# A change to a kernel

A Trainium2 kernel in raw Bass. Each change is traced through the code before it is run; then its result is given, and at the end why.

## The inputs

The reference program's inputs, by name, type and shape:

~~~text
L0_attn_X: float32 [8, 512, 256]
L0_attn_Wq: float32 [256, 1024]
L0_attn_Wk: float32 [256, 256]
L0_attn_Wv: float32 [256, 256]
L0_attn_Wpost: float32 [1024, 256]
L0_ffn_gate_w: float32 [64, 256]
L0_ffn_gate_bias: float32 [64]
L0_ffn_w_gate: float32 [64, 256, 128]
L0_ffn_w_up: float32 [64, 256, 128]
L0_ffn_w_down: float32 [64, 128, 256]
L1_attn_ln_g: float32 [256]
L1_attn_ln_b: float32 [256]
L1_attn_W_in: float32 [1024, 256]
L1_attn_W_x: float32 [96, 512]
L1_attn_W_dt: float32 [512, 64]
L1_attn_b_dt: float32 [512]
L1_attn_W_out: float32 [256, 512]
L1_attn_conv_w: float32 [512, 1, 4]
L1_attn_conv_b: float32 [512]
L1_attn_A_log: float32 [512, 16]
L1_attn_D_param: float32 [512]
L1_attn_alpha: float32 [1]
L1_ffn_W_in: float32 [2040, 256]
L1_ffn_b_in: float32 [2040]
L1_ffn_W_out: float32 [256, 2040]
~~~

## The kernel

This version passes the check below. Parts that the changes do not touch are left out, as marked.

~~~python
import concourse.bass as bass
from concourse import mybir
from contextlib import ExitStack
import numpy as np
NB, SEQ, DM = 8, 512, 256
P = 128
TILES = SEQ // P
NT = NB * TILES
KC = DM // P
HEADS, GROUPS, HD = 16, 4, 64
HPG = HEADS // GROUPS
EXPERTS, EG, TOPG, TOPK, CAP = 64, 8, 4, 8, 256
EPG = EXPERTS // EG
SLOTS = EXPERTS * CAP
ROUTE_SCALE = 2.5
DI, DS, DTR, DCONV = 512, 16, 64, 4
CB = DI // P
TREES, DEPTH = 8, 7
NODES = 2 ** (DEPTH + 1) - 1
INNER = 2 ** DEPTH - 1
HALF_STATES = DS // 2
# ... lines 22 to 37 stand in the diff
class Gate:
    def __init__(self, engine):
        self.engine, self.seen = engine, {}
    def wait_ge(self, sem, value):
        if value > self.seen.get(sem.name, 0):
            self.engine.wait_ge(sem, value)
            self.seen[sem.name] = value
class Parts:
# ... lines 46 to 53 left out
    def att_post(self, b, i): pass
    def att_s(self, b, i): pass
    def route(self, part, j): pass
    def scatter(self, part): pass
# ... lines 58 to 67 stand in the diff
    def tree_fetch(self, b): pass
    def tree_a(self, b, r): pass
    def tree_b(self, b, r): pass
    def tree_o(self, b): pass
# ... lines 72 to 88 left out
ATT_STEPS = HEADS * TILES
SSM_STEPS = 2 * CB * HALF_STATES
def in_order(E):
    def attention(b):
# ... lines 93 to 100 left out
        for n in range(ATT_STEPS + LAG_AV):
            E.att_step(b, n)
            yield 2.0
        for i in range(TILES):
            E.att_post(b, i)
            yield 3.5
            E.att_s(b, i)
    def routing(part):
# ... lines 109 to 120 stand in the diff
            E.exp_step(n)
# ... lines 122 to 132 stand in the diff
        yield 2.0
    def trees(b):
        E.tree_begin(b)
        yield 2.0
# ... lines 137 to 182 left out
    def run(g):
        for _ in g:
            pass
    def together(leader, *others):
        owed = [0.0] * len(others)
        for cost in leader:
            for j, (steps, share) in enumerate(others):
                owed[j] += share * cost
                while owed[j] > 0:
                    took = next(steps, None)
                    if took is None:
                        break
                    owed[j] -= took
# ... lines 196 to 207 left out
    def chain(*gens):
        for g in gens:
            yield from g
# ... lines 211 to 218 left out
    for part in range(PARTS):
        together(routing(part), (first, ATTENTION_PER_ROUTING))
        E.scatter(part)
    E.a_const()
    run(first)
# ... lines 224 to 232 stand in the diff
        layer, tree = mamba(b), trees(b)
        following = combine(b + 1) if b + 1 < NB else iter(())
        next(tree)
# ... lines 236 to 242 left out
def build_program(nc, X, Wq, Wk, Wv, Wpost, gateT, gate_bias, w_gate, w_up, w_down, ln_gb, WinT, WxT, WdtT,
# ... lines 244 to 246 left out
    ALU, ACT, AX = mybir.AluOpType, mybir.ActivationFunctionType, mybir.AxisListType
    ctx = ExitStack()
    def sem(name):
        return ctx.enter_context(nc.semaphore(name))
    def sems(name, n):
# ... lines 252 to 258 stand in the diff
    tri_sb, ones_sb = sb("tri_sb", [P, P], bf16), sb("ones_sb", [P, P], bf16)
    path_sb = sb("path_sb", [P, 2 * P], bf16)
    need_sb = sb("need_sb", [P, 2])
    ffn_b_sb = sb("ffn_b_sb", [P, 2 * TREES])
    ln_gb_sb = sb("ln_gb_sb", [P, 2, KC])
    chan_sb = sb("chan_sb", [P, CB, DCONV + 3])
# ... lines 265 to 268 left out
    Wk_sb = sb("Wk_sb", [P, KC, GROUPS * 2 * HD])
    Wv_sb = sb("Wv_sb", [P, KC, GROUPS * HD])
    Wpost_sb = sb("Wpost_sb", [P, HEADS // 2, DM])
    WinT_sb = sb("WinT_sb", [P, KC, 2 * DI])
    WxT_sb = sb("WxT_sb", [P, CB, DTR + 2 * DS])
    WdtT_sb = sb("WdtT_sb", [DTR, DI])
# ... lines 275 to 281 stand in the diff
    Qst = sb("Qst", [P, RING_Q, SEQ], f32r)
    V_sb = sb("V_sb", [P, TILES, GROUPS * HD])
    Pr = sb("Pr", [P, RING_P, SEQ])
# ... lines 285 to 292 stand in the diff
    rst = sb("rst", [P, TILES])
    g1 = sb("g1", [P, 2, TILES, DM])
    lnm = sb("lnm", [P, 2, 4, TILES])
    tree_in = [v.rearrange("p (b c) -> p b c", c=P) for v in (V_sb[:, 0, :], V_sb[:, 1, :], xaT[:, 0, 0:DM], xaT[:, 0, DM:SEQ])]
    tree_out = [V_sb[:, 2, :], V_sb[:, 3, :], xaT[:, 1, 0:DM], xaT[:, 1, DM:SEQ]]
    arena = sb("arena", [P, ARENA])
    at = [0]
    def part_of_arena(name, *dims, base=None):
        n = int(np.prod(dims))
        if base is not None:
            at[0] = base
        v = arena[:, at[0]:at[0] + n]
        if len(dims) == 2:
            v = v.rearrange("p (a b) -> p a b", b=dims[1])
        elif len(dims) == 3:
            v = v.rearrange("p (a b c) -> p a b c", b=dims[1], c=dims[2])
        at[0] += n
        assert at[0] <= ARENA, (name, at[0])
        return v
    hT = part_of_arena("hT", KC, SEQ, base=0)
    dt_sb, u_sb, y_sb = part_of_arena("dt", CB, SEQ), part_of_arena("u", CB, SEQ), part_of_arena("y", CB, SEQ)
    BC = part_of_arena("BC", HALF_STATES, 2, SEQ)
    dA, st_sb = part_of_arena("dA", RING_DA, SEQ), part_of_arena("st", RING_S, SEQ)
    slots_bc = BC.rearrange("p a b s -> p (a b) s")
# ... lines 317 to 338 stand in the diff
    xT1 = AT[:, 0:KC, :]
# ... lines 340 to 346 stand in the diff
    MY = MB
    def broadcast(src, n):
        return bass.AP(src.tensor, src.offset, [[0, P], [1, n]])
    def wide(src, dims):
        return bass.AP(src.tensor, src.offset, [list(src.ap[0])] + [list(d) for d in dims])
    def whole(v):
        return v.rearrange("p a b -> p (a b)")
    x_in = sems("x_in", NB)
# ... lines 355 to 361 stand in the diff
        return b
    def stats_x1(b):
        return NB + 2 * b
    def stats_ssm(b):
        return NB + 2 * b + 1
    first_norm, first_tr, first_xT, first_logits, first_scores = (sem("first_" + n) for n in ("norm", "tr", "xT", "logits", "scores"))
    x_att = sems("x_att", 2)
    (att_norm, att_tr, att_xT, att_vmm, att_v, att_proj, att_khi, att_klo, att_qhi, att_qlo, att_scored, att_max, att_exp, att_inv,
# ... lines 370 to 383 stand in the diff
    bc_in = sems("bc_in", HALF_STATES)
    (bc_out, ssm_norm, ssm_tr, ssm_h, ssm_in, ssm_conv, ssm_xs, ssm_xdmm, ssm_xd, ssm_dtmm, ssm_abs, ssm_max, ssm_skip, ssm_soft, ssm_dt, ssm_u,
     ssm_decay, ssm_input, ssm_scan, ssm_c_pool, ssm_c_dve, ssm_pair, ssm_sum, ssm_y, ssm_resmm, ssm_res, ssm_gated, ssm_outmm, ssm_fin) = (
         sem(n if n == "bc_out" else "ssm_" + n) for n in (
# ... lines 388 to 412 left out
    def _(sp):
        w = Gate(sp)
        def load_x(b):
            sp.dma_start(xn_all[:, b * TILES:(b + 1) * TILES, :], X[b].rearrange("(t p) d -> p t d", p=P)).then_inc(x_in[b], 16)
        class Sync(Parts):
            def loads(self):
                load_x(0)
                sp.dma_start(gw_sb, gateT.rearrange("(c p) e -> p c e", p=P)).then_inc(w_first, 16)
                sp.dma_start(bias_sb, broadcast(gate_bias, EXPERTS)).then_inc(w_first, 16)
                sp.dma_start(base_sb, broadcast(slot_base, EXPERTS)).then_inc(w_first, 16)
                sp.dma_start(glt_sb.rearrange("p a b -> p (a b)"), broadcast(glt, EG * EG)).then_inc(w_first, 16)
# ... lines 424 to 427 left out
                    load_x(b)
                w.wait_ge(dve_zero, 1)
                for i in range(N_ZERO):
# ... lines 431 to 444 stand in the diff
            def exp_begin(self):
                for n in range(RING_E):
                    self.fetch(n)
            def exp_step(self, n):
                if LAG_NARROW <= n < EXPERTS + LAG_NARROW - RING_E:
# ... lines 450 to 456 stand in the diff
                w.wait_ge(att_vmm, 2 * attended(b))
                w.wait_ge(tree_proj, 2 * TREES * b)
                if kind == "in":
# ... lines 460 to 503 left out
            def ssm_store(self, b):
                w.wait_ge(ssm_fin, 4 * TILES * (b + 1))
                sp.dma_start(out[b].rearrange("(t p) d -> p t d", p=P), x1[:, b % 2, :, :]).then_inc(stored[b % 2], 16)
            def end(self):
                for i in range(2):
                    w.wait_ge(stored[i], 16 * NB // 2)
# ... lines 510 to 513 left out
    def _(act):
        w = Gate(act)
        class Scalar(Parts):
# ... lines 517 to 523 left out
            def first(self, b):
                for c in range(KC):
                    w.wait_ge(first_tr, 2 * b + c + 1)
# ... lines 527 to 533 stand in the diff
                act.dma_start(WdtT_sb[:, :], WdtT).then_inc(w_ssm, 16)
            def a_const(self):
                w.wait_ge(w_small, W_SMALL)
                act.activation(A_sb[:, :, :], A_sb[:, :, :], ACT.Exp).then_inc(a_exp, 1)
            def att_begin(self, b):
                for c in range(KC):
# ... lines 540 to 544 left out
                    act.copy(xaT[:, c, :], bank[2 + c][:, :]).then_inc(att_xT, 1)
            def att_v(self, b, i):
                if i % 2:
                    w.wait_ge(att_vmm, 2 * b + i // 2 + 1)
                    act.copy(V_sb[:, i - 1:i + 1, :].rearrange("p a b -> p (a b)"), bank[2 + i // 2][:, :]).then_inc(att_v, 1)
            def high(self, b, kind, which):
                order, use = proj_use(b, kind, which)
                w.wait_ge(att_proj, use + 1)
                if kind == "k":
                    w.wait_ge(att_scored, HPG * TILES * (GROUPS * b + which - 1))
                    act.activation(Kst[:, which % 2, 0, :], bank[PROJ][:, :], ACT.Copy, scale=HD ** -0.5).then_inc(att_khi, 1)
# ... lines 556 to 567 left out
            def att_step(self, b, n):
# ... lines 569 to 579 left out
                if 0 <= m < ATT_STEPS and m % NORM_TURN == 0:
                    w.wait_ge(att_inv, b * ATT_STEPS + m + 1)
                    act.activation(Pr[:, m % RING_P, :], Pr[:, m % RING_P, :], ACT.Identity,
                                   scale=rowinv[:, m % RING_STAT:m % RING_STAT + 1]).then_inc(att_p_act, 1)
                m = n - LAG_T
                if 0 <= m < ATT_STEPS:
                    w.wait_ge(att_turned, b * ATT_STEPS + m + 1)
                    w.wait_ge(att_av, b * ATT_STEPS + m - RING_P + 1 if m >= RING_P else b * ATT_STEPS)
                    act.copy(PT[:, m % RING_P, :, :].rearrange("p a b -> p (a b)"), bank[PROBT][:, :]).then_inc(att_pt, 1)
                m = n - LAG_AV
                if m >= 0 and m % (2 * TILES) == 2 * TILES - 1:
# ... lines 591 to 594 left out
                    act.copy(AT[:, m // (2 * TILES), :], bank[AV][:, :]).then_inc(att_at, 1)
            def exp_step(self, n):
                n -= LAG_WIDEN
                if 0 <= n < EXPERTS:
                    w.wait_ge(exp_wide, n + 1)
                    w.wait_ge(exp_hidden, n - 1)
                    act.activation(sg[:, n % 2, :], bank[MB][:, 0:CAP], ACT.Silu).then_inc(exp_gated, 1)
                n -= LAG_NARROW - LAG_WIDEN
# ... lines 603 to 614 stand in the diff
                    w.wait_ge(att_postmm, TILES * attended(b))
                    w.wait_ge(tree_turn, 2 * b)
                    act.copy(xT1[:, c, :], bank[2 + c][:, :]).then_inc(tree_xT, 1)
            def tree_a(self, b, r):
                if r == TREES:
                    return
                for half, m in enumerate((INNER, P)):
# ... lines 622 to 624 left out
                    act.activation(act_sb[0:m, k, :], bank[half][0:m, :], ACT.Silu,
                                   bias=ffn_b_sb[0:m, 2 * r + half:2 * r + half + 1]).then_inc(tree_act, 1)
            def tree_o(self, b):
                w.wait_ge(tree_proj, 2 * TREES * (b + 1))
                for c in range(KC):
                    act.copy(oT[:, c, :], bank[3 + c][:, :]).then_inc(tree_oT, 1)
            def tree_g(self, b):
                for j in range(2):
                    w.wait_ge(tree_turn, 2 * b + j + 1)
                    w.wait_ge(stored[b % 2], 16 * (b // 2))
                    act.activation(g1[:, b % 2, 2 * j:2 * j + 2, :].rearrange("p a b -> p (a b)"), bank[j][:, :], ACT.Silu).then_inc(tree_g1, 1)
            def ssm_h(self, b):
                for c in range(KC):
                    w.wait_ge(ssm_tr, 2 * b + c + 1)
                    w.wait_ge(ssm_outmm, TILES * b)
                    w.wait_ge(exp_y, EXPERTS)
                    act.activation(hT[:, c, :], bank[MA + c][:, :], ACT.Identity, scale=ln_gb_sb[:, 0, c:c + 1],
                                   bias=ln_gb_sb[:, 1, c:c + 1]).then_inc(ssm_h, 1)
            def ssm_xs(self, b):
                w.wait_ge(ssm_conv, DCONV * CB * (b + 1))
                w.wait_ge(ssm_tr, 2 * b + 2)
                for cb in range(CB):
                    act.activation(xs[:, cb, :], y_sb[:, cb, :], ACT.Silu).then_inc(ssm_xs, 1)
            def ssm_xd(self, b):
                w.wait_ge(ssm_xdmm, b + 1)
                act.copy(xd[0:DTR + 2 * DS, :], bank[MA][0:DTR + 2 * DS, :]).then_inc(ssm_xd, 1)
            def ssm_dt(self, b, cb):
                w.wait_ge(ssm_dtmm, CB * b + cb + 1)
                act.activation(soft[:, cb, :], bank[(MA, MB)[cb % 2]][:, :], ACT.Abs, bias=chan_sb[:, cb, DCONV + 1:DCONV + 2]).then_inc(ssm_abs, 1)
            def ssm_soft(self, b):
                w.wait_ge(ssm_abs, CB * (b + 1))
                act.activation(whole(soft), whole(soft), ACT.Exp, scale=-1.0).then_inc(ssm_soft, 1)
                w.wait_ge(ssm_soft, 2 * b + 1)
                act.activation(whole(soft), whole(soft), ACT.Ln, bias=1.0).then_inc(ssm_soft, 1)
            def ssm_step(self, b, k):
# ... lines 660 to 666 left out
                act.activation(dA[:, k % RING_DA, :], dt_sb[:, cb, :], ACT.Exp, scale=A_sb[:, cb, s:s + 1]).then_inc(ssm_decay, 1)
            def ssm_silu(self, b, pair):
# ... lines 669 to 672 left out
                for cb in (2 * pair, 2 * pair + 1):
                    act.activation(res_sb[:, cb, :], bank[(MA, MB)[cb % 2]][:, :], ACT.Silu).then_inc(ssm_res, 1)
# ... lines 675 to 679 left out
    def _(dve):
        w = Gate(dve)
        steps = [0]
        def statistics(call, src, mean_of, inv_of):
# ... lines 684 to 692 left out
            dve.tensor_scalar(rst[:, :], bag[:, :, 1], EPS, None, ALU.add).then_inc(dve_stats, 1)
# ... lines 694 to 698 left out
        ROWS = ROUTE_TILES * EG
        T = ROUTE_TILES
        small = g1.rearrange("p a b c -> p (a b c)")
# ... lines 702 to 705 left out
        class Vector(Parts):
            def loads(self):
                dve.memset(zrows, 0.0).then_inc(dve_zero, 1)
# ... lines 709 to 719 left out
            def a_const(self):
                w.wait_ge(a_exp, 1)
                dve.tensor_scalar(A_sb[:, :, :], A_sb[:, :, :], -1.0, None, ALU.mult).then_inc(a_ok, 1)
# ... lines 723 to 726 left out
            def low(self, b, kind, which):
                if kind == "k":
                    w.wait_ge(att_khi, GROUPS * b + which + 1)
                    dve.scalar_tensor_tensor(Kst[:, which % 2, 1, :], bank[PROJ][:, :], HD ** -0.5, Kst[:, which % 2, 0, :].bitcast(fp32),
                                             ALU.mult, ALU.subtract).then_inc(att_klo, 1)
# ... lines 732 to 740 left out
            def att_step(self, b, n):
# ... lines 742 to 744 left out
                if 0 <= m < ATT_STEPS:
                    w.wait_ge(att_scored, b * ATT_STEPS + m + 1)
                    w.wait_ge(att_p_act, (b * ATT_STEPS + m - 1) // NORM_TURN)
                    dve.tensor_reduce(negmax[:, m % RING_STAT:m % RING_STAT + 1], bank[m % 3][:, :], AX.X, ALU.max, negate=True).then_inc(att_max, 1)
                m = n - LAG_NORM
                if 0 <= m < ATT_STEPS:
                    q4, r = m % RING_STAT, m % RING_P
                    w.wait_ge(att_exp, b * ATT_STEPS + m + 1)
                    dve.reciprocal(rowinv[:, q4:q4 + 1], rowsum[:, q4:q4 + 1]).then_inc(att_inv, 1)
                    if m % NORM_TURN:
                        w.wait_ge(att_inv, b * ATT_STEPS + m + 1)
                        dve.tensor_scalar(Pr[:, r, :], Pr[:, r, :], rowinv[:, q4:q4 + 1], None, ALU.mult).then_inc(att_p_dve, 1)
            def att_s(self, b, i):
                w.wait_ge(att_postmm, TILES * b + i + 1)
                dve.tensor_tensor(s_sb[:, b % 2, i, :], bank[2 + i % 2][:, 0:DM], s_sb[:, b % 2, i, :], ALU.add).then_inc(att_s, 1)
            def step(self, ins):
                ins.then_inc(routed, 1)
                steps[0] += 1
            def last_step(self):
# ... lines 764 to 770 stand in the diff
                K8 = narrow[5].rearrange("p (a b) -> p a b", b=TOPK)
                carry = [small[:, carry_at + (part + i) * EXPERTS:carry_at + (part + i + 1) * EXPERTS] for i in range(2)]
                G8 = "p a (g k) -> p (a g) k"
                sfc4, R14 = sfc.rearrange(G8, k=EPG), R1.rearrange(G8, k=EPG)
                gj = wide(gsum, [[EG, T], [0, EG], [1, EG]])
                gi = wide(gsum, [[EG, T], [1, EG], [0, EG]])
                r4 = "p a (i j) -> p a i j"
                sel_b = R3.rearrange(flat)[:, 0:T * EXPERTS // 2].bitcast(bf16)
                sel3 = sel_b.rearrange("p (a b) -> p a b", b=EXPERTS)
                tot = sfc.rearrange(flat).rearrange("p (b a) -> p a b", a=T)
                keep = R2.rearrange(flat)
                pre = x1.rearrange("p a b c -> p (a b c)")[:, part * T * EXPERTS:(part + 1) * T * EXPERTS]
                by_tile = pre.rearrange("p (b a) -> p a b", a=T)
                self.last_step()
# ... lines 785 to 791 stand in the diff
                    self.step(dve.tensor_tensor(R14, sfc4, wide(m1, [[1, ROWS], [0, EPG]]), ALU.is_equal))
                    self.last_step()
                    self.step(dve.tensor_reduce(n1, R14, AX.X, ALU.add))
                elif j == 1:
                    self.step(dve.scalar_tensor_tensor(R1, R1, -BIG, sfc, ALU.mult, ALU.add))
                    self.last_step()
# ... lines 798 to 820 left out
                elif j == 4:
                    for t in range(T):
                        ins = dve.max(K8[:, t, :], sfc[:, t, :])
                    self.step(ins)
                    self.last_step()
                    for t in range(T):
                        ins = dve.match_replace(R1[:, t, :], K8[:, t, :], sfc[:, t, :], -3.4e38)
                    self.step(ins)
# ... lines 829 to 834 stand in the diff
                    dve.tensor_copy(tot, bank[7].rearrange("p (a b) -> p a b", b=EXPERTS)).then_inc(route_copied, 1)
                    self.step(dve.memset(keep, 1.0))
                    self.last_step()
                    if part == 0:
                        dve.memset(carry[0], 0.0)
                    self.step(dve.memset(keep.rearrange("p (b a) -> p b a", a=T)[:, :, 0:1], 0.0))
                    self.last_step()
                    w.wait_ge(route_copied, 2 * part + 2)
                    self.step(dve.tensor_tensor_scan(pre, keep, sfc.rearrange(flat), 0.0, ALU.mult, ALU.add))
                    self.last_step()
                    dve.tensor_tensor(carry[1], carry[0], by_tile[:, T - 1, :], ALU.add).then_inc(routed, 1)
# ... lines 846 to 848 left out
                elif j == 6:
# ... lines 850 to 858 left out
                    for t in range(T):
                        ins = dve.max(K8[:, t, :], R1[:, t, :])
                    self.step(ins)
                else:
                    idx = m1.rearrange("p (a b) -> p a b", b=TOPK)
                    self.step(dve.tensor_scalar(idx, K8, 0.0, GONE, ALU.is_equal, ALU.mult))
                    self.last_step()
# ... lines 866 to 904 stand in the diff
                    w.wait_ge(exp_wide, n - 1)
                    dve.tensor_copy(xeT[:, n % 2, :, :].rearrange("p a b -> p (a b)"), bank[MA][:, :]).then_inc(exp_xT, 1)
                n -= LAG_WIDEN
                if 0 <= n < EXPERTS:
                    w.wait_ge(exp_gated, n + 1)
# ... lines 910 to 941 stand in the diff
                w.wait_ge(pool_rsqrt, stats_x1(b) + 1)
                w.wait_ge(tree_tr, 2 * b)
                w.wait_ge(ssm_norm, b)
                normalise(xn1, x1[:, b % 2], lnm[:, b % 2, 0, :], lnm[:, b % 2, 1, :]).then_inc(x1_norm, 1)
            def tree_a(self, b, r):
# ... lines 947 to 949 left out
                if r < TREES:
# ... lines 951 to 953 left out
                    dve.tensor_scalar(dec_sb[0:INNER, r % 2, :], bank[0][0:INNER, :], ffn_b_sb[0:INNER, 2 * r:2 * r + 1], 0.0,
                                      ALU.add, ALU.is_gt).then_inc(tree_dec, 1)
            def mask(self, b, r, half):
# ... lines 957 to 962 left out
                dve.scalar_tensor_tensor(masked[k][0:m, :], bank[2][0:m, :], need_sb[0:m, half:half + 1], act_sb[0:m, k, :],
                                         ALU.is_ge, ALU.mult).then_inc(tree_mask, 1)
            def ssm_stats(self, b):
                w.wait_ge(x1_norm, b + 1)
# ... lines 967 to 969 left out
                w.wait_ge(pool_rsqrt, stats_ssm(b) + 1)
                self.arena_free(b)
                normalise(z_sb, xn1, lnm[:, b % 2, 2, :], lnm[:, b % 2, 3, :]).then_inc(ssm_norm, 1)
# ... lines 973 to 979 stand in the diff
                    w.wait_ge(ssm_outmm, TILES * b)
                    w.wait_ge(ssm_fin, 4 * TILES * b)
                    w.wait_ge(ssm_input, SSM_STEPS * b)
                    w.wait_ge(ssm_c_pool, SSM_STEPS // 2 * min(b, NB - 2))
            def ssm_in(self, b, cb):
                bk = (MA, MB)[cb % 2]
                at = DCONV * (CB * b + cb)
                w.wait_ge(ssm_in, CB * b + cb + 1)
                dve.tensor_scalar(y_sb[:, cb, :], bank[bk][:, :], chan_sb[:, cb, DCONV - 1:DCONV], chan_sb[:, cb, DCONV:DCONV + 1],
                                  ALU.mult, ALU.add).then_inc(ssm_conv, 1)
                for j in range(1, DCONV):
                    w.wait_ge(ssm_conv, at + j)
                    dve.scalar_tensor_tensor(y_sb[:, cb, j:], bank[bk][:, 0:SEQ - j], chan_sb[:, cb, DCONV - 1 - j:DCONV - j],
                                             y_sb[:, cb, j:], ALU.mult, ALU.add).then_inc(ssm_conv, 1)
            def ssm_dt(self, b, cb):
                w.wait_ge(ssm_abs, CB * b + cb + 1)
                dve.tensor_scalar(dt_sb[:, cb, :], bank[(MA, MB)[cb % 2]][:, :], chan_sb[:, cb, DCONV + 1:DCONV + 2], 0.0,
                                  ALU.add, ALU.max).then_inc(ssm_max, 1)
                w.wait_ge(ssm_xs, CB * (b + 1))
                dve.tensor_scalar(y_sb[:, cb, :], xs[:, cb, :], chan_sb[:, cb, DCONV + 2:DCONV + 3], None, ALU.mult).then_inc(ssm_skip, 1)
            def ssm_u(self, b):
                w.wait_ge(ssm_max, CB * (b + 1))
                w.wait_ge(ssm_soft, 2 * b + 2)
                dve.tensor_tensor(whole(dt_sb), whole(dt_sb), whole(soft), ALU.add).then_inc(ssm_dt, 1)
                w.wait_ge(ssm_dt, b + 1)
                dve.tensor_tensor(whole(u_sb), whole(dt_sb), whole(xs), ALU.mult).then_inc(ssm_u, 1)
            def ssm_step(self, b, k):
                m = k - LAG_SCAN
                if 0 <= m < SSM_STEPS:
# ... lines 1009 to 1011 left out
                    dve.tensor_tensor_scan(v, dA[:, m % RING_DA, :], v, 0.0, ALU.mult, ALU.add).then_inc(ssm_scan, 1)
                m = k - LAG_C
                if 0 <= m < SSM_STEPS:
                    n = m % HALF_STATES
                    rnd = m // (CB * HALF_STATES)
                    if n % 2 or tensor_idle(b):
# ... lines 1018 to 1020 left out
                        dve.tensor_tensor(v, v, BC[:, n, 1, :], ALU.mult).then_inc(ssm_c_dve, 1)
                m = k - LAG_ADD
                if 0 <= m < SSM_STEPS and m % 2 and not tensor_idle(b):
# ... lines 1024 to 1026 left out
                    dve.tensor_tensor(v, v, st_sb[:, m % RING_S, :], ALU.add).then_inc(ssm_pair, 1)
                m = k - LAG_S
                if m >= 0 and m % HALF_STATES == HALF_STATES - 1:
# ... lines 1030 to 1034 left out
                    dve.tensor_tensor(y_sb[:, cb, :], bank[MY][:, :], y_sb[:, cb, :], ALU.add).then_inc(ssm_y, 1)
            def ssm_gate(self, b):
                w.wait_ge(ssm_res, CB * (b + 1))
                w.wait_ge(ssm_y, 2 * CB * (b + 1))
                dve.tensor_tensor(whole(y_sb), whole(y_sb), whole(res_sb), ALU.mult).then_inc(ssm_gated, 1)
            def ssm_out(self, b, i):
                fin, bk, sl = fin_sb[:, i, :], (MA, MB)[i % 2], b % 2
                at = 4 * (TILES * b + i)
                w.wait_ge(ssm_input, SSM_STEPS * (b + 1))
                w.wait_ge(ssm_c_pool, SSM_STEPS // 2 * min(b + 1, NB - 2))
                dve.tensor_scalar(fin, x1[:, sl, i, :], lnm[:, sl, 0, i:i + 1], lnm[:, sl, 1, i:i + 1], ALU.subtract, ALU.mult).then_inc(ssm_fin, 1)
                w.wait_ge(ssm_outmm, TILES * b + i + 1)
                w.wait_ge(ssm_fin, at + 1)
                w.wait_ge(w_small, W_SMALL)
                dve.scalar_tensor_tensor(fin, bank[bk][:, 0:DM], alpha_sb[:, 0:1], fin, ALU.mult, ALU.add).then_inc(ssm_fin, 1)
                w.wait_ge(ssm_fin, at + 2)
                w.wait_ge(tree_g1, 2 * (b + 1))
                dve.tensor_tensor(fin, fin, g1[:, sl, i, :], ALU.mult).then_inc(ssm_fin, 1)
                w.wait_ge(ssm_fin, at + 3)
                dve.tensor_tensor(x1[:, sl, i, :], x1[:, sl, i, :], fin, ALU.add).then_inc(ssm_fin, 1)
        in_order(Vector())
    @block.gpsimd
    def _(pool):
# ... lines 1058 to 1062 left out
        class Pool(Parts):
# ... lines 1064 to 1071 left out
                rsqrt(stats_first(b), stats0[:, b * TILES:(b + 1) * TILES, 1])
            def scatter(self, part):
                w.wait_ge(route_idx, part + 1)
                w.wait_ge(zeroed, 16 * N_ZERO)
# ... lines 1076 to 1094 stand in the diff
                rsqrt(stats_ssm(b), lnm[:, b % 2, 3, :])
            def ssm_step(self, b, k):
                if k < SSM_STEPS:
                    rnd, cb, n = ssm_place(k)
# ... lines 1099 to 1109 left out
                    pool.tensor_tensor(st_sb[:, k % RING_S, :], u_sb[:, cb, :], BC[:, n, 0, :], ALU.mult).then_inc(ssm_input, 1)
                m = k - LAG_C
                if 0 <= m < SSM_STEPS and m % 2 == 0 and not tensor_idle(b):
# ... lines 1113 to 1115 left out
                    pool.tensor_tensor(v, v, BC[:, n, 1, :], ALU.mult).then_inc(ssm_c_pool, 1)
        in_order(Pool())
    @block.tensor
    def _(pe):
# ... lines 1120 to 1126 left out
        class Tensor(Parts):
            def first(self, b):
# ... lines 1129 to 1134 left out
                w.wait_ge(first_scores, b - 1)
# ... lines 1136 to 1157 left out
            def product(self, b, kind, which):
                order, use = proj_use(b, kind, which)
                ks = [i for i in range(use % len(order)) if order[i][0] == "k"]
                w.wait_ge(first_scores, NB)
                w.wait_ge(att_klo, GROUPS * b + len(ks))
                w.wait_ge(att_qlo, HEADS * b + 2 * (use % len(order) - len(ks)))
                for c in range(KC):
                    weight = (Wk_sb if kind == "k" else Wq_sb)[:, c, which * P:(which + 1) * P]
# ... lines 1166 to 1170 left out
            def att_step(self, b, n):
# ... lines 1172 to 1189 left out
                if 0 <= m < ATT_STEPS:
                    r = m % RING_P
                    place = b * ATT_STEPS + m
                    if m % NORM_TURN:
                        w.wait_ge(att_p_dve, (NORM_TURN - 1) * (place // NORM_TURN) + m % NORM_TURN)
                    else:
                        w.wait_ge(att_p_act, place // NORM_TURN + 1)
                    w.wait_ge(att_v, 2 * (b + 1))
                    w.wait_ge(att_pt, place)
# ... lines 1199 to 1213 left out
            def att_post(self, b, i):
# ... lines 1215 to 1218 left out
                for p in range(HEADS // 2):
                    ins = pe.matmul(bank[bk][:, 0:DM], AT[:, p, i * P:(i + 1) * P], Wpost_sb[:, p, :], start=(p == 0), stop=(p == HEADS // 2 - 1))
                ins.then_inc(att_postmm, 1)
# ... lines 1222 to 1228 stand in the diff
                w.wait_ge(route_copied, 2 * part)
                for i, weight in enumerate((tri_sb, ones_sb)):
                    pe.matmul(bank[6 + i][:, :], weight[:, :], sel_b, start=True, stop=True).then_inc(route_pos, 1)
            def exp_step(self, n):
                if n < EXPERTS:
                    r = n % RING_E
                    w.wait_ge(xe_in[r], 16 * (n // RING_E + 1))
                    w.wait_ge(route_copied, 2 * PARTS)
                    w.wait_ge(exp_xT, n)
                    w.wait_ge(exp_y, n - 2)
# ... lines 1239 to 1241 left out
                    ins.then_inc(exp_turn, 1)
                n -= LAG_WIDEN
                if 0 <= n < EXPERTS:
                    r = n % RING_E
                    w.wait_ge(exp_xT, n + 1)
                    w.wait_ge(we_in[r], 48 * (n // RING_E + 1))
                    w.wait_ge(exp_hidden, n)
                    for j in range(2):
                        weight = we[:, r, j, :].rearrange("p (c i) -> p c i", c=KC)
# ... lines 1251 to 1254 left out
                if 0 <= n < EXPERTS:
# ... lines 1256 to 1258 left out
                    w.wait_ge(exp_y, n)
                    for s in range(2):
                        ins = pe.matmul(bank[MA][:, s * DM:(s + 1) * DM], he[:, n % 2, s * P:(s + 1) * P], we[:, r, 2, :], start=True, stop=True)
                    ins.then_inc(exp_narrow, 1)
            def tree_begin(self, b):
                w.wait_ge(x1_norm, b + 1)
# ... lines 1265 to 1318 left out
            def ssm_h(self, b):
                w.wait_ge(ssm_norm, b + 1)
                w.wait_ge(exp_y, EXPERTS)
# ... lines 1322 to 1338 left out
            def ssm_dt(self, b, cb):
# ... lines 1340 to 1343 left out
                pe.matmul(bank[(MA, MB)[cb % 2]][:, :], WdtT_sb[:, cb * P:(cb + 1) * P], xd[0:DTR, :], start=True, stop=True).then_inc(ssm_dtmm, 1)
# ... lines 1345 to 1397 left out
    before = np.tril(np.ones((EG, EG), f), -1)
# ... lines 1399 to 1419 left out
~~~

## The check

Each version is built for the chip and then run in the instruction-level simulator with its race detector on. The run must end, and the outputs must be finite and agree with the reference within bounds. A version can fail by a data race, a semaphore race, a deadlock, NaN or inf, wrong values, a read of memory that it has not written, or a refusal by the build. The simulator fills memory that was never written with NaN and refuses most reads of bytes that still belong to an earlier tile.

## Change 1, to the kernel above

~~~diff
--- before.py
+++ after.py
@@ -22,16 +22,16 @@
 EPS = 1e-5
 ROUTE_TILES = SEQ // EXPERTS
 PARTS = NT // ROUTE_TILES
+ROW = DM + EXPERTS
 RING_Q, RING_P, RING_STAT = 3, 3, 4
 LAG_MAX, LAG_EXP, LAG_NORM, LAG_T, LAG_AV = 1, 2, 3, 4, 6
 NORM_TURN = 4
 RING_E, LAG_WIDEN, LAG_NARROW = 5, 1, 2
-RING_ROWS, LAG_ROWS = 4, 2
 RING_DA, RING_S = 3, 8
 LAG_SCAN, LAG_C, LAG_ADD, LAG_S = 2, 3, 4, 5
 ARENA = 20992
 FIRST_AHEAD, ATTENTION_PER_ROUTING = 1, 0.6
-SECOND_AHEAD, ATTENTION_PER_EXPERTS, WEIGHTS_PER_EXPERTS, ATTENTION_PER_COMBINE = 45, 0.25, 0.6, 0.6
+SECOND_AHEAD, ATTENTION_PER_EXPERTS, ATTENTION_PER_COMBINE = 45, 0.25, 0.6
 COMBINE_PER_OTHERS, COMBINE_PER_TREES, OTHERS_PER_LAYER = 0.22, 0.6, 1.95
 BIG = 3.0e38
 GONE = 65536.0
@@ -58,10 +58,9 @@
     def a_const(self): pass
     def exp_begin(self): pass
     def exp_step(self, n): pass
-    def weigh(self, part, j): pass
     def cmb_begin(self, b): pass
     def cmb_step(self, b, n): pass
-    def cmb_tile(self, b, i): pass
+    def cmb_gate(self, b): pass
     def cmb_stats(self, b): pass
     def cmb_norm(self, b): pass
     def tree_begin(self, b): pass
@@ -109,12 +108,6 @@
         for j in range(8):
             E.route(part, j)
             yield 2.2
-    def weights(part):
-        E.weigh(part, -1)
-        yield 2.2
-        for k in range(TOPK):
-            E.weigh(part, k)
-            yield 1.7
     def experts():
         E.exp_begin()
         for n in range(EXPERTS + LAG_NARROW):
@@ -122,11 +115,12 @@
             yield 3.0
     def combine(b):
         E.cmb_begin(b)
-        for n in range(TILES * TOPK + LAG_ROWS):
+        for n in range(TILES * TOPK):
             E.cmb_step(b, n)
             yield 1.5
-            if n >= LAG_ROWS and (n - LAG_ROWS) % TOPK == TOPK - 1:
-                E.cmb_tile(b, (n - LAG_ROWS) // TOPK)
+        yield 3.0
+        E.cmb_gate(b)
+        yield 3.0
         E.cmb_stats(b)
         yield 2.0
         E.cmb_norm(b)
@@ -224,9 +218,7 @@
     second = attention(1)
     for _ in range(SECOND_AHEAD):
         next(second)
-    slot_weights = chain(*(weights(part) for part in range(PARTS)))
-    together(experts(), (second, ATTENTION_PER_EXPERTS), (slot_weights, WEIGHTS_PER_EXPERTS))
-    run(slot_weights)
+    together(experts(), (second, ATTENTION_PER_EXPERTS))
     together(combine(0), (second, ATTENTION_PER_COMBINE))
     run(second)
     for b in range(NB):
@@ -252,7 +244,7 @@
         return [sem(f"{name}{i}") for i in range(n)]
     def sb(name, shape, dt=fp32):
         return ctx.enter_context(nc.sbuf_tensor(name, shape, dt))
-    xbuf = nc.dram_tensor("xbuf", [SLOTS, DM], fp32, kind="Internal").ap()
+    xbuf = nc.dram_tensor("xbuf", [SLOTS, ROW], fp32, kind="Internal").ap()
     ybuf = nc.dram_tensor("ybuf", [SLOTS, DM], fp32, kind="Internal").ap()
     bc_dram = nc.dram_tensor("bc_dram", [NB, 2 * DS, SEQ], fp32, kind="Internal").ap()
     ident = sb("ident", [P, P])
@@ -275,7 +267,6 @@
     WoutT_sb = sb("WoutT_sb", [P, CB, DM])
     stats0 = sb("stats0", [P, NT, 2])
     slot_idx = sb("slot_idx", [P, NT, TOPK], i32)
-    slot_w = sb("slot_w", [P, NT, TOPK])
     s_sb = sb("s_sb", [P, 2, TILES, DM])
     xaT = sb("xaT", [P, KC, SEQ])
     Kst = sb("Kst", [P, 2, 2, SEQ], f32r)
@@ -285,8 +276,7 @@
     PT = sb("PT", [P, RING_P, TILES, P])
     AT = sb("AT", [P, HEADS // 2, SEQ])
     negmax, rowsum, rowinv = (sb(n, [P, RING_STAT]) for n in ("negmax", "rowsum", "rowinv"))
-    rows_sb = sb("rows_sb", [P, RING_ROWS, DM])
-    acc_sb = sb("acc_sb", [P, DM])
+    acc_sb = sb("acc_sb", [P, TILES, DM])
     x1 = sb("x1", [P, 2, TILES, DM])
     xn1 = sb("xn1", [P, TILES, DM])
     bst, bag = sb("bst", [P, TILES, 6]), sb("bag", [P, TILES, 2])
@@ -317,22 +307,19 @@
     xs, xd, soft = slots_bc[:, 0:CB, :], slots_bc[:, CB, :], slots_bc[:, CB + 1:2 * CB + 1, :]
     res_sb, fin_sb = slots_bc[:, 0:CB, :], slots_bc[:, CB:CB + 2, :].rearrange("p a (b c) -> p (a b) c", c=DM)
     z_sb = BC.rearrange("p a b s -> p (a b s)")[:, 0:TILES * DM].rearrange("p (t d) -> p t d", d=DM)
-    xn_all = part_of_arena("xn_all", NT, DM, base=0)
-    RT = [part_of_arena(f"route{i}", NT, EXPERTS) for i in range(5)]
-    xe = part_of_arena("xe", RING_E, 2, DM, base=0)
+    rows_all = part_of_arena("rows_all", NT, ROW, base=0)
+    xn_all, scores = rows_all[:, :, 0:DM], rows_all[:, :, DM:ROW]
+    RT = [part_of_arena(f"route{i}", NT, EXPERTS) for i in range(4)]
+    ROWS_Z = 4
+    gw_sb = part_of_arena("gw", KC, EXPERTS)
+    bias_sb, base_sb = part_of_arena("bias", EXPERTS), part_of_arena("base", EXPERTS)
+    glt_sb, zrows = part_of_arena("glt", EG, EG), part_of_arena("zrows", ROWS_Z * ROW)
+    xe = part_of_arena("xe", RING_E, 2, ROW, base=0)
     xeT = part_of_arena("xeT", 2, KC, CAP)
     we = part_of_arena("we", RING_E, 3, 2 * P)
-    sg = part_of_arena("sg", 2, CAP)
-    assert at[0] <= NT * DM
-    he = part_of_arena("he", 2, CAP, base=NT * DM + NT * EXPERTS)
+    sg, he = part_of_arena("sg", 2, CAP), part_of_arena("he", 2, CAP)
     ye = part_of_arena("ye", 2, 2, DM)
-    route0_end = NT * DM + 5 * NT * EXPERTS
-    gw_sb = arena[:, route0_end:route0_end + KC * EXPERTS].rearrange("p (a b) -> p a b", b=EXPERTS)
-    bias_sb = arena[:, route0_end + 128:route0_end + 192]
-    base_sb = arena[:, route0_end + 192:route0_end + 256]
-    glt_sb = arena[:, route0_end + 256:route0_end + 320].rearrange("p (a b) -> p a b", b=EG)
-    zrows = arena[:, route0_end + 320:route0_end + 320 + NT * EXPERTS]
-    assert route0_end + 320 + NT * EXPERTS <= ARENA
+    assert at[0] <= NT * ROW
     act_sb = AT[:, 4:8, :]
     masked = [Pr[:, 0, :], Pr[:, 1, :], Pr[:, 2, :], PT[:, 0, :, :].rearrange("p b c -> p (b c)")]
     dec_sb = PT[:, 1, :, :].rearrange("p b c -> p (b c)").bitcast(bf16).rearrange("p (a b) -> p a b", b=SEQ)
@@ -340,7 +327,6 @@
     oT = AT[:, KC:2 * KC, :]
     stage = AT.rearrange("p a b -> p (a b)")
     xT_first = (xaT, AT[:, KC:2 * KC, :])
-    scores = RT[0]
     bank = [ctx.enter_context(nc.psum_tensor(f"bank{i}", [P, SEQ], fp32)) for i in range(8)]
     PROBT, AV, PROJ = 3, 4, 5
     MA, MB = 6, 7
@@ -355,7 +341,6 @@
     w_first, w_small, w_att, w_ssm, zeroed = sem("w_first"), sem("w_small"), sem("w_att"), sem("w_ssm"), sem("zeroed")
     pool_const, dve_zero, dve_tri, dve_path, a_exp, a_ok = (sem(n) for n in ("pool_const", "dve_zero", "dve_tri", "dve_path", "a_exp", "a_ok"))
     W_FIRST, W_SMALL, W_ATT, W_SSM = 16 * 4, 16 * 8, 16 * 7, 16 * 4
-    ROWS_Z = NT * EXPERTS // DM
     N_ZERO = SLOTS // (P * ROWS_Z)
     dve_stats, pool_rsqrt = sem("dve_stats"), sem("pool_rsqrt")
     def stats_first(b):
@@ -370,14 +355,14 @@
      att_p_dve, att_p_act, att_turned, att_pt, att_av, att_at, att_postmm, att_s) = (sem("att_" + n) for n in (
          "norm", "tr", "xT", "vmm", "v", "proj", "khi", "klo", "qhi", "qlo", "scored", "max", "exp", "inv",
          "p_dve", "p_act", "turned", "pt", "av", "at", "postmm", "s"))
-    routed, route_sel, route_pos, route_copied, route_idx, scattered, weighed = (sem(n) for n in (
-        "routed", "route_sel", "route_pos", "route_copied", "route_idx", "scattered", "weighed"))
+    routed, route_sel, route_pos, route_copied, route_idx, scattered = (sem(n) for n in (
+        "routed", "route_sel", "route_pos", "route_copied", "route_idx", "scattered"))
     N_SCATTER = NT * TOPK
     xe_in, we_in, y_out = sems("xe_in", RING_E), sems("we_in", RING_E), sems("y_out", 2)
     exp_turn, exp_xT, exp_wide, exp_gated, exp_hidden, exp_narrow, exp_y = (sem("exp_" + n) for n in (
         "turn", "xT", "wide", "gated", "hidden", "narrow", "y"))
-    x_cmb, gathered, stored = sems("x_cmb", 2), sems("gathered", RING_ROWS), sems("stored", 2)
-    rows_zero, cmb_acc, cmb_silu, cmb_gate, cmb_x1, x1_norm = (sem(n) for n in ("rows_zero", "cmb_acc", "cmb_silu", "cmb_gate", "cmb_x1", "x1_norm"))
+    x_cmb, gathered, stored = sems("x_cmb", 2), sems("gathered", TILES), sems("stored", 2)
+    cmb_zero, cmb_silu, cmb_gate, cmb_x1, x1_norm = (sem(n) for n in ("cmb_zero", "cmb_silu", "cmb_gate", "cmb_x1", "x1_norm"))
     tree_in_w, tree_out_w = sems("tree_in_w", 2), sems("tree_out_w", 2)
     (tree_tr, tree_xT, tree_logit, tree_act, tree_dec, tree_path, tree_mask, tree_proj, tree_oT, tree_turn, tree_g1) = (sem("tree_" + n) for n in (
         "tr", "xT", "logit", "act", "dec", "path", "mask", "proj", "oT", "turn", "g1"))
@@ -431,14 +416,13 @@
                     sp.dma_start(xbuf[i * P * ROWS_Z:(i + 1) * P * ROWS_Z, :].rearrange("(p r) d -> p (r d)", p=P), zrows).then_inc(zeroed, 16)
             def att_begin(self, b):
                 if b >= 2:
-                    w.wait_ge(cmb_x1, TILES * (b - 1))
+                    w.wait_ge(cmb_x1, b - 1)
                 sp.dma_start(s_sb[:, b % 2], X[b].rearrange("(t p) d -> p t d", p=P)).then_inc(x_att[b % 2], 16)
             def fetch(self, n):
                 r = n % RING_E
                 w.wait_ge(scattered, 16 * N_SCATTER)
-                w.wait_ge(exp_turn, n - RING_E + 1)
+                w.wait_ge(exp_y, n - RING_E + 1)
                 sp.dma_start(xe[:, r, :, :], xbuf[n * CAP:(n + 1) * CAP, :].rearrange("(c p) d -> p c d", p=P)).then_inc(xe_in[r], 16)
-                w.wait_ge(exp_narrow, n - RING_E + 1)
                 for j, src in enumerate((w_gate[n], w_up[n])):
                     sp.dma_start(we[:, r, j, :].rearrange("p (c i) -> p c i", c=KC), src.rearrange("(c p) i -> p c i", p=P)).then_inc(we_in[r], 16)
                 sp.dma_start(we[:, r, 2, :], w_down[n]).then_inc(we_in[r], 16)
@@ -450,7 +434,7 @@
                     self.fetch(n + RING_E - LAG_NARROW)
             def cmb_begin(self, b):
                 w.wait_ge(stored[b % 2], 16 * (b // 2))
-                w.wait_ge(weighed, PARTS)
+                w.wait_ge(scattered, 16 * N_SCATTER)
                 sp.dma_start(x1[:, b % 2, :, :], X[b].rearrange("(t p) d -> p t d", p=P)).then_inc(x_cmb[b % 2], 16)
             def tree_w(self, b, kind, r):
                 w.wait_ge(att_av, ATT_STEPS * attended(b))
@@ -527,7 +511,8 @@
                     w.wait_ge(first_logits, b - 1)
                     act.copy(xT_first[b % 2][:, c, :], bank[c + 2 * (b % 2)][:, :]).then_inc(first_xT, 1)
                 w.wait_ge(first_logits, b + 1)
-                act.activation(whole(scores[:, b * TILES:(b + 1) * TILES, :]), bank[4 + b % 2][:, 0:TILES * EXPERTS], ACT.Sigmoid).then_inc(first_scores, 1)
+                act.activation(scores[:, b * TILES:(b + 1) * TILES, :], bank[4 + b % 2][:, 0:TILES * EXPERTS].rearrange("p (a b) -> p a b", b=EXPERTS),
+                               ACT.Sigmoid).then_inc(first_scores, 1)
             def ssm_weights(self):
                 for dst, src in ((WinT_sb, WinT), (WxT_sb, WxT), (WoutT_sb, WoutT)):
                     act.dma_start(dst[:, :, :], src.rearrange("(c p) n -> p c n", p=P)).then_inc(w_ssm, 16)
@@ -603,12 +588,15 @@
                 if 0 <= n < EXPERTS:
                     w.wait_ge(exp_narrow, n + 1)
                     w.wait_ge(y_out[n % 2], 16 * (n // 2))
-                    act.copy(ye[:, n % 2, :, :].rearrange("p a b -> p (a b)"), bank[MA][:, :]).then_inc(exp_y, 1)
+                    for s in range(2):
+                        ins = act.activation(ye[:, n % 2, s, :], bank[MA][:, s * DM:(s + 1) * DM], ACT.Identity, scale=xe[:, n % RING_E, s, DM + n:DM + n + 1])
+                    ins.then_inc(exp_y, 1)
                     w.wait_ge(exp_y, n + 1)
                     act.dma_start(ybuf[n * CAP:(n + 1) * CAP, :].rearrange("(c p) d -> p c d", p=P), ye[:, n % 2, :, :]).then_inc(y_out[n % 2], 16)
-            def cmb_tile(self, b, i):
-                w.wait_ge(cmb_acc, TOPK * (b * TILES + i + 1))
-                act.activation(acc_sb[:, :], acc_sb[:, :], ACT.Silu).then_inc(cmb_silu, 1)
+            def cmb_gate(self, b):
+                for i in range(TILES):
+                    w.wait_ge(gathered[i], 16 * TOPK * (b + 1))
+                act.activation(whole(acc_sb), whole(acc_sb), ACT.Silu).then_inc(cmb_silu, 1)
             def tree_begin(self, b):
                 for c in range(KC):
                     w.wait_ge(tree_tr, 2 * b + c + 1)
@@ -764,7 +752,8 @@
                 w.wait_ge(routed, steps[0])
             def route(self, part, j):
                 t0, t1 = part * T, (part + 1) * T
-                scores, sfc, R1, R2, R3 = (v[:, t0:t1, :] for v in RT)
+                score = scores[:, t0:t1, :]
+                sfc, R1, R2, R3 = (v[:, t0:t1, :] for v in RT)
                 flat = "p a b -> p (a b)"
                 narrow = [small[:, (part * 6 + i) * ROWS:(part * 6 + i + 1) * ROWS] for i in range(6)]
                 m1, m2, n1, gsum, gpen = narrow[:5]
@@ -785,7 +774,7 @@
                 if j == 0:
                     w.wait_ge(first_scores, t1 // TILES)
                     w.wait_ge(w_first, W_FIRST)
-                    self.step(dve.tensor_tensor(sfc, scores, wide(bias_sb, [[0, T], [1, EXPERTS]]), ALU.add))
+                    self.step(dve.tensor_tensor(sfc, score, wide(bias_sb, [[0, T], [1, EXPERTS]]), ALU.add))
                     self.last_step()
                     self.step(dve.tensor_reduce(m1, sfc4, AX.X, ALU.max))
                     self.last_step()
@@ -829,6 +818,16 @@
                     self.last_step()
                     dve.tensor_tensor(sel3, R1, sfc, ALU.not_equal).then_inc(route_sel, 1)
                 elif j == 5:
+                    den = m2[:, 0:T]
+                    self.step(dve.tensor_tensor(score, score, sel3, ALU.mult))
+                    self.last_step()
+                    self.step(dve.tensor_reduce(den, score, AX.X, ALU.add))
+                    self.last_step()
+                    self.step(dve.tensor_scalar(den, den, 1e-20, None, ALU.add))
+                    self.last_step()
+                    self.step(dve.reciprocal(den, den))
+                    self.last_step()
+                    self.step(dve.scalar_tensor_tensor(score, score, ROUTE_SCALE, wide(den, [[1, T], [0, EXPERTS]]), ALU.mult, ALU.mult))
                     w.wait_ge(route_pos, 2 * part + 1)
                     dve.tensor_copy(R1, bank[6].rearrange("p (a b) -> p a b", b=EXPERTS)).then_inc(route_copied, 1)
                     w.wait_ge(route_pos, 2 * part + 2)
@@ -866,39 +865,6 @@
                     self.step(dve.scalar_tensor_tensor(idx, K8, -1.0, idx, ALU.add, ALU.add))
                     self.last_step()
                     dve.tensor_copy(slot_idx[:, t0:t1, :], idx).then_inc(route_idx, 1)
-            def weigh(self, part, k):
-                t0, t1 = part * T, (part + 1) * T
-                scores, sfc, R1, R2, R3 = (v[:, t0:t1, :] for v in RT)
-                den = small[:, part * 6 * ROWS:part * 6 * ROWS + T]
-                K8 = small[:, (part * 6 + 5) * ROWS:(part * 6 + 6) * ROWS].rearrange("p (a b) -> p a b", b=TOPK)
-                sel3 = R3.rearrange("p a b -> p (a b)")[:, 0:T * EXPERTS // 2].bitcast(bf16).rearrange("p (a b) -> p a b", b=EXPERTS)
-                self.last_step()
-                w.wait_ge(weighed, part)
-                if k < 0:
-                    self.step(dve.tensor_tensor(scores, scores, sel3, ALU.mult))
-                    self.last_step()
-                    w.wait_ge(route_idx, part + 1)
-                    self.step(dve.tensor_reduce(den, scores, AX.X, ALU.add))
-                    self.last_step()
-                    self.step(dve.tensor_scalar(den, den, 1e-20, None, ALU.add))
-                    self.last_step()
-                    self.step(dve.reciprocal(den, den))
-                    self.last_step()
-                    self.step(dve.tensor_scalar(den, den, ROUTE_SCALE, None, ALU.mult))
-                    self.last_step()
-                    self.step(dve.tensor_tensor(scores, scores, wide(den, [[1, T], [0, EXPERTS]]), ALU.mult))
-                    self.last_step()
-                    self.step(dve.tensor_tensor(scores, scores, R2, ALU.mult))
-                    return
-                self.step(dve.tensor_tensor(R2, R1, wide(K8[:, :, k:k + 1], [[TOPK, T], [0, EXPERTS]]), ALU.is_equal))
-                self.last_step()
-                self.step(dve.tensor_tensor(R2, R2, scores, ALU.mult))
-                self.last_step()
-                ins = dve.tensor_reduce(slot_w[:, t0:t1, k], R2, AX.X, ALU.add)
-                if k == TOPK - 1:
-                    ins.then_inc(weighed, 1)
-                else:
-                    self.step(ins)
             def exp_step(self, n):
                 if n < EXPERTS:
                     w.wait_ge(exp_turn, n + 1)
@@ -910,32 +876,17 @@
                     w.wait_ge(exp_narrow, n - 1)
                     dve.tensor_tensor(he[:, n % 2, :], bank[MB][:, CAP:2 * CAP], sg[:, n % 2, :], ALU.mult).then_inc(exp_hidden, 1)
             def cmb_begin(self, b):
-                if b == 0:
-                    dve.memset(rows_sb[:, :, :], 0.0).then_inc(rows_zero, 1)
-            def cmb_step(self, b, n):
-                m = n - LAG_ROWS
-                if m < 0:
-                    return
-                i, k, r = m // TOPK, m % TOPK, m % RING_ROWS
-                place = b * TILES * TOPK + m
-                weight = slot_w[:, b * TILES + i, k:k + 1]
-                w.wait_ge(gathered[r], 16 * (place // RING_ROWS + 1))
-                if k == 0:
-                    w.wait_ge(weighed, PARTS)
-                    w.wait_ge(cmb_x1, b * TILES + i)
-                    dve.tensor_scalar(acc_sb[:, :], rows_sb[:, r, :], weight, None, ALU.mult).then_inc(cmb_acc, 1)
-                else:
-                    w.wait_ge(cmb_acc, place)
-                    dve.scalar_tensor_tensor(acc_sb[:, :], rows_sb[:, r, :], weight, acc_sb[:, :], ALU.mult, ALU.add).then_inc(cmb_acc, 1)
-            def cmb_tile(self, b, i):
-                w.wait_ge(cmb_silu, b * TILES + i + 1)
+                w.wait_ge(cmb_x1, b)
+                dve.memset(acc_sb[:, :, :], 0.0).then_inc(cmb_zero, 1)
+            def cmb_gate(self, b):
+                w.wait_ge(cmb_silu, b + 1)
                 w.wait_ge(att_s, TILES * (b + 1))
-                dve.tensor_tensor(acc_sb[:, :], acc_sb[:, :], s_sb[:, b % 2, i, :], ALU.mult).then_inc(cmb_gate, 1)
-                w.wait_ge(cmb_gate, b * TILES + i + 1)
+                dve.tensor_tensor(whole(acc_sb), whole(acc_sb), whole(s_sb[:, b % 2]), ALU.mult).then_inc(cmb_gate, 1)
+                w.wait_ge(cmb_gate, b + 1)
                 w.wait_ge(x_cmb[b % 2], 16 * (b // 2 + 1))
-                dve.tensor_tensor(x1[:, b % 2, i, :], x1[:, b % 2, i, :], acc_sb[:, :], ALU.add).then_inc(cmb_x1, 1)
+                dve.tensor_tensor(whole(x1[:, b % 2]), whole(x1[:, b % 2]), whole(acc_sb), ALU.add).then_inc(cmb_x1, 1)
             def cmb_stats(self, b):
-                w.wait_ge(cmb_x1, TILES * (b + 1))
+                w.wait_ge(cmb_x1, b + 1)
                 statistics(stats_x1(b), x1[:, b % 2], lnm[:, b % 2, 0, :], lnm[:, b % 2, 1, :])
             def cmb_norm(self, b):
                 w.wait_ge(dve_stats, 4 * stats_x1(b) + 4)
@@ -973,7 +924,6 @@
             def arena_free(self, b):
                 if b == 0:
                     w.wait_ge(scattered, 16 * N_SCATTER)
-                    w.wait_ge(weighed, PARTS)
                     for i in range(2):
                         w.wait_ge(y_out[i], 16 * EXPERTS // 2)
                 else:
@@ -1076,19 +1026,16 @@
                 for t in range(part * ROUTE_TILES, (part + 1) * ROUTE_TILES):
                     w.wait_ge(first_norm, t // TILES + 1)
                     for k in range(TOPK):
-                        pool.indirect_dma_start(xbuf, bass.IndirectOffsetOnAxis(ap=slot_idx[:, t, k:k + 1], axis=0), xn_all[:, t, :], None,
+                        pool.indirect_dma_start(xbuf, bass.IndirectOffsetOnAxis(ap=slot_idx[:, t, k:k + 1], axis=0), rows_all[:, t, :], None,
                                                 bounds_check=SLOTS - 1, oob_is_err=False).then_inc(scattered, 16)
             def cmb_step(self, b, n):
-                if n >= TILES * TOPK:
-                    return
-                i, k, r = n // TOPK, n % TOPK, n % RING_ROWS
-                place = b * TILES * TOPK + n
+                k, i = n // TILES, n % TILES
                 for j in range(2):
                     w.wait_ge(y_out[j], 16 * EXPERTS // 2)
-                w.wait_ge(rows_zero, 1)
-                w.wait_ge(cmb_acc, place - RING_ROWS + 1)
-                pool.indirect_dma_start(rows_sb[:, r, :], None, ybuf, bass.IndirectOffsetOnAxis(ap=slot_idx[:, b * TILES + i, k:k + 1], axis=0),
-                                        bounds_check=SLOTS - 1, oob_is_err=False).then_inc(gathered[r], 16)
+                w.wait_ge(cmb_zero, b + 1)
+                w.wait_ge(gathered[i], 16 * (b * TOPK + k))
+                pool.indirect_dma_start(acc_sb[:, i, :], None, ybuf, bass.IndirectOffsetOnAxis(ap=slot_idx[:, b * TILES + i, k:k + 1], axis=0),
+                                        bounds_check=SLOTS - 1, oob_is_err=False, compute_op=ALU.add).then_inc(gathered[i], 16)
             def cmb_stats(self, b):
                 rsqrt(stats_x1(b), lnm[:, b % 2, 1, :])
             def ssm_stats(self, b):
@@ -1222,7 +1169,7 @@
             def route(self, part, j):
                 if j != 5:
                     return
-                sel_b = RT[4][:, part * ROUTE_TILES:(part + 1) * ROUTE_TILES, :].rearrange("p a b -> p (a b)")[:, 0:ROUTE_TILES * EXPERTS // 2].bitcast(bf16)
+                sel_b = RT[3][:, part * ROUTE_TILES:(part + 1) * ROUTE_TILES, :].rearrange("p a b -> p (a b)")[:, 0:ROUTE_TILES * EXPERTS // 2].bitcast(bf16)
                 w.wait_ge(route_sel, part + 1)
                 w.wait_ge(dve_tri, 1)
                 w.wait_ge(pool_const, 4)
~~~

### Trace

1. Hunks in order.
- Constants: `ROW = DM + EXPERTS` = 320; `RING_ROWS`, `LAG_ROWS`, `WEIGHTS_PER_EXPERTS` go.
- Schedule: the `weights` generator goes; `combine` runs 32 steps, then `cmb_gate`.
- `xbuf` becomes [16384, 320]; `slot_w` and `rows_sb` go; `acc_sb` becomes [128, 4, 256].
- - Arena: `rows_all` holds `xn_all` and `scores` interleaved; `RT` has 4 entries; `xe` grows; `sg`, `he`, `ye` move.
- Semaphores: `weighed`, `rows_zero`, `cmb_acc` go; `cmb_zero` comes; `gathered` has one per tile.
- SP: `cmb_x1` counts per batch; `fetch` waits on `exp_y`; `cmb_begin` waits on `scattered`.
- ACT: sigmoid into strided `scores`; scaled `ye`; batch-wide Silu.
- DVE: `route` uses `score` and normalises it in j == 5; `weigh` goes; the combine is rewritten; `arena_free` loses a wait.
- Pool: scatters 320-wide rows; gathers with `compute_op=ALU.add`.
- PE: `sel_b` moves from `RT[4]` to `RT[3]`.

2. Arena sizes, in fp32 elements. `rows_all` 32·320 = 10240; four `RT` of 2048 reach 18432; `gw` 18560; `bias` and `base` 18688; `glt` 18752; `zrows` 4·320 = 1280 reaches 20032, below 20992. The expert set: `xe` 3200, `xeT` 4224, `we` 5·3·256 reaches 8064, `sg` and `he` 9088, `ye` 10112, below 10240. Both asserts hold. `acc_sb` grows by 3 KiB per partition, while `rows_sb` frees 4 KiB and `slot_w` 1 KiB.

3. Zero fill. `N_ZERO` = 16384/(128·4) = 32 transfers of 128·4 rows, each 1280 elements per partition. All of `xbuf` is covered, weight columns included, so empty slots read zero. The scatter waits `w.wait_ge(zeroed, 16 * N_ZERO)`. Closed.

4. Does the scattered row hold finished weights? The scatter waits `route_idx`, incremented at the end of j == 7. The last score write is a `self.step(...)` in j == 5, and later `last_step` calls on DVE wait for it. So `score` is complete before `route_idx`, and `xn_all` is covered by `first_norm`. Closed.

5. `fetch`. For n = 0..4 the value `n - RING_E + 1` is at most 0, so the `exp_y` wait does not block. For n = 5 it waits `exp_y` ≥ 1: expert 0 has been scaled out of `xe` slot 0. Since `exp_y` for an expert follows `exp_narrow`, it also covers the weights in `we`. At SP step n the fetch of n + 3 needs expert n − 2, which does not depend on that fetch; no cycle. The scale `xe[:, n % RING_E, s, DM + n:DM + n + 1]` is a [128, 1] fp32 operand, legal for ACT, and column DM + n is expert n's weight in that slot's row. `xe_in` was waited on by PE before the chain leading to `exp_narrow`, so the bytes are there.

6. Combine. For b = 0 the memset is published by `cmb_zero` = 1. Step n = 0: k = 0, i = 0, wait `gathered[0]` ≥ 0; n = 4: k = 1, i = 0, wait ≥ 16; n = 31: k = 7, i = 3, wait ≥ 112. Each accumulate waits for the full completion of its predecessor on that tile, which the Trainium skill demands for accumulating DMAs; the issue is from GpSimd, the engine it names for accumulate. ACT waits 16·8·(b + 1) = 128 on every tile. Next batch: the memset waits `cmb_x1` ≥ b, which follows the read of `acc_sb` by the last add. The in-place Silu and multiply are linked by `cmb_silu` and `cmb_gate`. SP `att_begin(b)` for b = 2 waits `cmb_x1` ≥ 1, after batch 0's `s_sb` read. Closed.

7. `arena_free` for b = 0 still waits `scattered` and both `y_out` sums of 512; these cover the final `xe` and `ye` use, and no `weigh` reads remain. PE's `sel_b` is on `RT[3]`, which is `R3` in the new four-way unpacking. The names agree.

8. New j == 5 head. The first new instruction is `self.step(dve.tensor_tensor(score, score, sel3, ALU.mult))`. Who publishes `sel3`? At the end of j == 4: `dve.tensor_tensor(sel3, R1, sfc, ALU.not_equal).then_inc(route_sel, 1)`. That increment goes to `route_sel`, not to `routed`, and `steps[0]` does not grow.

9. Which wait precedes the read? The common head of `route` ends in `self.last_step()`, that is `w.wait_ge(routed, steps[0])`. That value was reached by the instruction before `sel3`'s write, and j == 4 itself already waited for it, so `Gate` emits nothing at all if no step intervened. The wait `w.wait_ge(route_pos, 2 * part + 1)` does imply `route_sel` through PE, but it stands after the five new instructions. In the earlier version `weigh` read `sel3` long after DVE had passed that `route_pos` wait.

10. Does the queue order suffice? The Trainium skill's VectorE page says that a same-engine read-after-write on DVE is not made safe by the DRAIN: the reader can see stale tail data without a semaphore. The code follows this elsewhere, as in `w.wait_ge(att_inv, ...)` between a `reciprocal` and its reader on the same engine. So the read of `sel3` is unordered against its write when the two are adjacent.

11. Could interleaved attention order them? `together(routing(part), (first, ATTENTION_PER_ROUTING))` gives 0.6·2.2 = 1.32 of owed cost per routing step, while an attention step costs 2.0 once `att_step` runs. So on some routing steps no attention step is taken, and over four parts an adjacent j == 4 and j == 5 pair is likely. An intervening `low` only waits for ACT, and PE reaches its `route_sel` wait only in its own j == 5, after that step, so those do not order `sel3` either. The opening costs of `attention` are left out, so the exact parts cannot be listed.

12. The remaining j == 5 chain: `den` on `m2`, the add, the reciprocal and the scaling are separated by `last_step`. The final score multiply is followed by a copy into `R1`, which is disjoint. PE reads `sel_b` at the same time as DVE; these two reads of SBUF do not conflict.

13. Weighing: the accumulating gathers, the scaled copy and the arena all close. One fault is left: the read of `sel3` in j == 5 has no wait on `route_sel`. Routing runs before experts and combine, so it is met early, and the race detector should report the `sel3` write against the `score` multiply. The forecast is a data race; the main doubt is whether an interleaved attention wait hides it in all four parts.

Verdict before the run: it fails with a data race (chance of passing: 8 in 100).

### Result

The version failed with a data race.

~~~text
RaceCondition: Single-core race (core 0)
READ(arena) without proper synchronization with prior op WRITE(arena) which is DVE instruction #153, but this READ is only synchronized with DVE instructions through #152.
Prior Instruction I-7086 : DVE TensorTensor wait:S[routed]>=19 out=[dt.bfloat16@arena_set+32768:[[41984, 128], [1, 512]]] in=[dt.float32@arena_set+12288:[[20992, 128], [1, 512]], dt.float32@arena_set+10240:[[20992, 128], [1, 512]]] op=AluOpType.not_equal  update:S[route_sel]++1
Current Instruction I-7087 : DVE TensorTensor out=[dt.float32@arena_set+256:[[20992, 128], [320, 8], [1, 64]]] in=[dt.float32@arena_set+256:[[20992, 128], [320, 8], [1, 64]], dt.bfloat16@arena_set+32768:[[41984, 128], [1, 512]]] op=AluOpType.mult  update:S[routed]++1
~~~

## Trying a fix

Steps 8 to 10 found this. I-7086, DVE #153, is the `not_equal` write of `sel3`, incrementing `route_sel`; I-7087 is the added `mult` reading it, ordered only through #152. `w.wait_ge(route_sel, part + 1)` before that read supplies the missing completion.

~~~diff
--- before.py
+++ after.py
@@ -820,4 +820,5 @@
                 elif j == 5:
                     den = m2[:, 0:T]
+                    w.wait_ge(route_sel, part + 1)
                     self.step(dve.tensor_tensor(score, score, sel3, ALU.mult))
                     self.last_step()
~~~

Each part increments `route_sel` once, at the end of j == 4, so `part + 1` is reached by an instruction DVE has already issued and cannot deadlock. The remaining new steps in j == 5 wait through `routed`, and the scatter follows `route_idx`. No space changes. The risk is a later fault in the wider rows, the scaled `ye` or the accumulating gathers, which the first run never reached; their counts close on paper. Chance of passing: 84 in 100.

The patched version passed the check.

The run confirms that waiting on `route_sel` clears the race, and that the wider rows, the scaled `ye` copy and the accumulating gathers pass with it; the patched version was not run on a chip. The patch cures the fault. It holds DVE only for its own preceding write, gives up no part of the change, and the printed code shows no other reader of `sel3` that needs mending.

## Why change 1 failed

The deciding rule, from the Trainium skill's VectorE page, is that DVE queue order does not make a read after a write safe. Before the change, `weigh` read `sel3` after DVE had passed `w.wait_ge(route_pos, 2 * part + 1)`, which PE raises only after `route_sel`. The page measured stale reads of a tile's tail by the next op; this reader starts at the first column of equally long data, so harm on a chip is unclear.

The trace in hindsight. The forecast of a data race was right. Steps 8 to 10 decided it, and they hold.

The arena totals recount to 20032 and 10112, the zero fill to 32 transfers, and the gather waits to 16, 112 and 128.

Step 11 rested on left-out attention costs, and called an adjacent pair only likely. The result settles that doubt: the write and the read are consecutive, and the unshifted offsets (10240 for `sfc`, 256 for `score`) place them in part 0. The accumulating gathers, scaled `ye` copy and `fetch` waits that steps 5 and 6 closed stand unchanged in the patched version.

To carry over. When a read is moved earlier on the same DVE queue, check which semaphore its producer raises and whether a wait on it, direct or through another engine, or a wait on a later compute instruction of that queue, or an explicit drain, still stands before the read. A helper such as `last_step()` covers the queue only up to the last instruction that increments its own counter.
